# A change to a kernel

A Trainium2 kernel in raw Bass. Each change is traced through the code before it is run; then its result is given, and at the end why.

## The inputs

From the reference program:

~~~python
kernel_name = 'mk_early_fusion_d1_tok_img768_r4_ad33c6'
~~~

The reference program's inputs, by name, type and shape:

~~~text
x: float32 [4, 3, 64, 64]
txt: float32 [4, 128, 192]
L0_tok_W0: float32 [64, 48]
L0_tok_b0: float32 [64]
L0_tok_W1: float32 [64, 192]
L0_tok_b1: float32 [64]
L0_tok_W2: float32 [64, 768]
L0_tok_b2: float32 [64]
L0_tok_Wf: float32 [192, 192]
L0_tok_bf: float32 [192]
L0_tok_idx0: int32 [4096]
L0_tok_idx1: int32 [1024]
L0_tok_idx2: int32 [256]
L0_attn_in_proj_w: float32 [384, 192]
L0_attn_conv_w: float32 [192, 1, 4]
L0_attn_conv_b: float32 [192]
L0_attn_dt_w: float32 [192, 192]
L0_attn_dt_b: float32 [192]
L0_attn_B_w: float32 [16, 192]
L0_attn_C_w: float32 [16, 192]
L0_attn_A_log: float32 [192, 16]
L0_attn_D_param: float32 [192]
L0_attn_out_w: float32 [192, 192]
L0_attn_ln_g: float32 [192]
L0_attn_ln_b: float32 [192]
L0_ffn_Wr: float32 [8, 192]
L0_ffn_Wi: float32 [8, 768, 192]
L0_ffn_bi: float32 [8, 768]
L0_ffn_Wo: float32 [8, 192, 768]
L0_ffn_bo: float32 [8, 192]
~~~

## The kernel

This version passes the check below. Parts that the changes do not touch are left out, as marked.

~~~python
from contextlib import ExitStack
import concourse.bass as bass
import numpy as np
from concourse import mybir
F32 = mybir.dt.float32
BF16 = mybir.dt.bfloat16
I32 = mybir.dt.int32
U32 = mybir.dt.uint32
ALU = mybir.AluOpType
ACT = mybir.ActivationFunctionType
AX_X = mybir.AxisListType.X
P = 128
NB = 4
C = 192
CB = C - P
NJ = 3
L = NJ * P
NT = NJ * NB
# ... lines 19 to 21 left out
N_IMG = 256
G0, G1, G2 = 32, 8, 2
S = 16
K = 4
U = 2 * L
E = 8
F = 768
FC = F // P
FH = F // 2
W_UA, W_UB, W_BI = 0, F, F + FH
W_DN = W_BI + FC
W_E = W_DN + FC * C + 2
# ... lines 34 to 39 left out
TOPK = 2
CW = C + CB
XW = CW + TOPK
# ... lines 43 to 49 stand in the diff
HALF = (P - 1) / 2
LOG1P_SCALE = 0.0051261021233726485
LOG1P_PAIRS = [(-2.32946677, 0.4346165), (-0.08503787, 3.2738333), (-1.43055841, 2.7158022), (1.00917879, 1.1116931)]
C_ID = 0
C_ROW = C_ID + P
C_NEG = C_ROW + 2 * S
C_E8 = C_NEG + 2
# ... lines 57 to 64 stand in the diff
T_HI = T_LO + P * TOPK * NT
T_TOK = T_HI + MT * TOPK * NT
T_UP = T_TOK + TOPK * NT
T_ONE = T_UP + P
N_TAB = T_ONE + P
H_W, H_CB, H_DTB, H_D, H_A = 0, 4, 5, 6, 7
N_CH = H_A + S
def constants():
    c = np.zeros((P, N_CST + N_TAB // 2), np.float32)
    c[:, C_ID:C_ID + P] = np.eye(P)
# ... lines 75 to 78 left out
        c[64 * pair + S:64 * pair + 3 * S, C_NEG] = -1
        c[64 * pair + 2 * S:64 * pair + 3 * S, C_NEG + 1] = -1
    c[:, C_E8:C_E8 + E] = np.arange(E)
# ... lines 82 to 88 stand in the diff
    return c
def routing_table():
    t = np.zeros((P, N_TAB), np.float32)
    t[:, T_LO:T_HI] = np.repeat(np.arange(P) - HALF, TOPK * NT)
    t[:, T_HI:T_TOK] = P * np.repeat(np.arange(MT), TOPK * NT)
    j, b = np.divmod(np.arange(NT), NB)
    t[:, T_TOK:T_UP] = np.tile(NJ * b + j + 1, TOPK)
    t[:, T_UP:T_ONE] = np.triu(np.ones((P, P)), 1)
    t[:, T_ONE:] = 1
    return (t.view(np.uint32) >> 16).astype(np.uint16).view(np.float32)
def interpolation(n_in, copies):
    pos = np.clip((np.arange(N_IMG) + 0.5) * (n_in / N_IMG) - 0.5, 0, n_in - 1)
# ... lines 101 to 109 left out
def build(nc, d, out):
    with ExitStack() as ctx:
        def sb(name, shape, dt=F32):
            return ctx.enter_context(nc.sbuf_tensor(name, shape, dt))
        def sem(name):
            return ctx.enter_context(nc.semaphore(name))
        cst = sb("cst", [P, N_CST])
# ... lines 117 to 136 left out
        bo = sb("bo", [P, C])
        w_all = sb("w_all", [P, E * W_E])
        h_tok = sb("h_tok", [P, NJ, NB, C])
        xn = sb("xn", [P, NJ, NB, C + E])
        x_cm = sb("x_cm", [P, NT * XF])
        u_cm = sb("u_cm", [P, 6 * L])
        z_cm = sb("z_cm", [P, 6 * L])
        dt_cm = sb("dt_cm", [P, 6 * L])
        dtu_cm = sb("dtu_cm", [P, 6 * L])
# ... lines 146 to 165 left out
        ends = sb("ends", [P, 1 + E])
# ... lines 167 to 169 left out
        tok_in = sb("tok_in", [P, MT], I32)
        tok_row = sb("tok_row", [P, MT], I32)
        texi = sb("texi", [1, MT], I32)
# ... lines 173 to 216 left out
        below, all_ones = tab[:, T_UP:T_ONE], tab[:, T_ONE:N_TAB]
        tables = decay[:, :, :].rearrange("p a c -> p (a c)")
        used = 0
        def table(parts, *dims):
            nonlocal used
            size = int(np.prod(dims))
            t = tables[0:parts, used:used + size]
            used += size
            if len(dims) == 1:
                return t
            names = "abc"[:len(dims)]
            return t.rearrange(f"p ({' '.join(names)}) -> p {' '.join(names)}", **dict(zip(names, dims)))
        idf = table(P, NT, TOPK)
# ... lines 230 to 246 stand in the diff
        xf = x_cm[:, 0:NT * XF].rearrange("p (t c) -> p t c", t=NT)
# ... lines 248 to 254 stand in the diff
        ps = ctx.enter_context(nc.psum_tensor("ps", [P, 8, 512], F32))
        def q3(t):
            return t.rearrange("p (q n) -> p q n", q=6)
# ... lines 258 to 265 stand in the diff
        ld_tok = sem("ld_tok")
        ld_in = sem("ld_in")
        ld_mix = sem("ld_mix")
# ... lines 269 to 344 left out
        shift_rdy = sem("shift_rdy")
        top_step = sem("top_step")
        route = sem("route")
# ... lines 348 to 353 stand in the diff
        h_final = sem("h_final")
        x_sent = sem("x_sent")
        xin_l = [sem(f"xin_l{q}") for q in range(NX)]
        xe_ps = sem("xe_ps")
        xe_rdy = sem("xe_rdy")
        up_rdy = sem("up_weights")
        dn_rdy = sem("down_weights")
        up_ps = sem("up_ps")
        hid_rdy = sem("hid_rdy")
# ... lines 363 to 370 stand in the diff
        NORMS = [(0, 2), (0, 0), (0, 1), (1, 0), (2, 0), (1, 1), (2, 1), (1, 2), (2, 2)]
        WARM = {"input weights": 10, "coarse levels": 2, "fine patches": 2, "patches": 7, "normed rows": 7, "convolution": 2,
                "first step": 10, "last rows": 11, "slots": 20, "bias rows": 1, "first tile": 4}
        STEPS = NJ * S
# ... lines 375 to 420 left out
        def expert_loop(eng, step):
            for i in range(NX):
                step(i, i)
            with eng.Fori(1, (MT - 2) // NX) as m:
                for q in range(NX):
                    step(m * NX + q, q)
            for i in range(NX * ((MT - 2) // NX), MT):
                step(i, i % NX)
        def is_at_least(i, n):
            return not isinstance(i, int) or i >= n
        def is_below(i, n):
            return not isinstance(i, int) or i < n
        ROUTE_CNT = 4
# ... lines 434 to 442 stand in the diff
            sp.dma_start(h_tok[:, 2, :, :], d["txt"].rearrange("b p c -> p b c")).then_inc(h_ready, 16)
            sp.dma_start(cst[:, :], d["cst"][:, 0:N_CST]).then_inc(ld_cst, 16)
            sp.dma_start(ip_a[:, :], d["ip_a"]).then_inc(ld_in, 16)
            for half in range(2):
                sp.dma_start(ip_b[CB * half:CB * half + CB, :], d["ip_b"]).then_inc(ld_in, 16)
            for dst, src in ((chan[:, :, :], d["chan"]), (w1T, d["w1T"]), (w2T, d["w2T"]), (w0T, d["w0T"]),
                             (b12[:, :], d["b12"]), (b0[:, :], d["b0"]), (wf_hi, d["wf_hi"]), (wf_lo, d["wf_lo"]),
                             (i12[0:64, :], d["i1"][0:64, 0:N_IMG]), (i12[64:80, :], d["i2"][0:16, 0:N_IMG])):
                sp.dma_start(dst, src).then_inc(ld_tok, 16)
            sp.dma_start(dw[:, :, :], d["dw"]).then_inc(ld_tok, 16)
            for dst, src in ((bc[:, :, 0:3 * S], d["bc"][:, :, 0, 0:3 * S]), (bc[:, :, 3 * S:4 * S], d["bc"][:, :, 1, 0:S]),
                             (ow[:, :, 0:C], d["ow"]), (wr[:, :, :], d["wr"]), (bo[:, :], d["bo"])):
                sp.dma_start(dst, src).then_inc(ld_mix, 16)
            by_channel = d["ln_gb"].rearrange("o g c -> c o g")
            for k in range(2):
                sp.dma_start(gb_c[:, 0, k:k + 1], by_channel[0:P, :, k]).then_inc(ld_mix, 16)
                for half in range(2):
                    sp.dma_start(gb_c[CB * half:CB * half + CB, 1, k:k + 1], by_channel[P:C, :, k]).then_inc(ld_mix, 16)
            sp.dma_start(ln_gb[:, :, :], d["ln_gb"].to_broadcast([P, 2, C])).then_inc(ld_mix, 16)
            def store_bc(n):
                sp.wait_ge(bc_copied, n + 1)
# ... lines 464 to 471 left out
            def broadcast_row(dst, row, signal):
                sp.dma_start(dst[:, 0:4 * P], bc_dram[row:row + 1, :].to_broadcast([P, 4 * P])).then_inc(signal, 16)
# ... lines 474 to 477 left out
            def broadcast_c(at):
                r = at % RING
                if at >= RING:
                    sp.wait_ge(hc_rdy, at - RING + 1)
                broadcast_row(c_sb[r], 2 * S * (at // S) + S + at % S, c_ready[r])
            def broadcast_b(at):
                if at >= 6:
                    sp.wait_ge(pool_driven, pool_drives(at - 6))
                broadcast_row(b_wide_sb, 2 * S * (at // S) + at % S, b_ready)
            def load_expert(e, piece, pieces):
                w = W_E // pieces
# ... lines 489 to 500 stand in the diff
            sp.wait_ge(bc_stored, 16 * 4)
            for at in range(RING):
                broadcast_c(at)
            broadcast_b(5)
            loaded = 0
            for at in range(RING, STEPS):
# ... lines 507 to 509 left out
                if at == S - 2:
                    sp.wait_ge(bc_stored, 16 * 8)
# ... lines 512 to 515 left out
                if at == S:
                    sp.wait_ge(xt_ready, 6)
                    sp.wait_ge(dtu_rdy, 3)
                if at == 2 * S + 7:
                    sp.wait_ge(summed, 2 * S + 1)
                    sp.dma_start(u_cm[:, 0:N_TAB // 2], d["cst"][:, N_CST:N_CST + N_TAB // 2]).then_inc(ld_tab, 16)
# ... lines 522 to 524 left out
            assert loaded == len(loads)
            sp.wait_ge(summed, STEPS)
            for e in range(E - LATE, E - 1):
                load_expert(e, 0, 1)
            send_rows(2)
            sp.wait_ge(route, ROUTE_GATES)
            for j in range(NJ):
# ... lines 532 to 543 stand in the diff
            def gather(dst, table, col, signal):
                pool.indirect_dma_start(dst, None, d[table], bass.IndirectOffsetOnAxis(
                    ap=gidx[:, col:col + 1].bitcast(U32), axis=0)).then_inc(signal, 16)
# ... lines 547 to 553 left out
            def add_shift(n):
                pool.wait_ge(xn_ready, n + 1)
                nc.gpsimd.tensor_tensor(h_tok[:, JS[n], :, :], h_tok[:, JS[n], :, :],
                                        ln_gb[:, 1:2, :].to_broadcast([P, NB, C]), ALU.add).then_inc(hb_rdy, 1)
# ... lines 558 to 578 left out
            for at in range(STEPS - 1):
# ... lines 580 to 586 left out
                nc.gpsimd.tensor_tensor(segments(hcs[at % 2]), inner(states[at % 2]), segments(c_sb[at % RING]),
                                        ALU.mult).then_inc(hc_rdy, 1)
# ... lines 589 to 595 stand in the diff
            def refill(i):
                pool.wait_ge(xe_ps, i - NX + 1)
                pool.wait_ge(gate_rdy, i - NX + 1)
# ... lines 599 to 616 stand in the diff
            def coarse_transposes():
                pe.wait_ge(rearr, 1)
# ... lines 619 to 637 left out
            def token_rows(n, bank, at):
                for i in range(2):
                    o = ps[:, bank, at + 4 * E * i:at + 4 * E * i + 4 * E]
                    for half in range(2):
                        b = 2 * half + i
                        nc.tensor.matmul(o[:, 2 * E * half:2 * E * half + 2 * E], xt_a[:, P * b:P * b + P], w_rt[:, 0, :],
                                         start=(half == 0), stop=False, skip_group_check=True)
                    mm = nc.tensor.matmul(o, xt_b[:, P * i:P * i + P], w_two[:, :, :].rearrange("p h e -> p (h e)"),
                                          start=False, stop=True, skip_group_check=True)
                mm.then_inc(rows_ps, 1)
# ... lines 648 to 763 left out
            def two(o):
# ... lines 765 to 794 left out
            def keep_warm(n, bank):
                for _ in range(n):
                    nc.tensor.matmul(ps[:, bank, 0:256], ident, cst[:, 0:256], start=True, stop=True)
# ... lines 798 to 856 left out
            def sum_states(at):
# ... lines 858 to 861 left out
                nc.tensor.matmul(sums[:, 0:4 * P], ident, hcs[at % 2][:, 0:4 * P], start=False, stop=at % S == S - 1,
                                 skip_group_check=True)
# ... lines 864 to 886 left out
            def out_projection(j, i):
                if i == 0:
                    pe.wait_ge(y_step, j + 1)
                for b in (i, 2 + i):
                    nc.tensor.matmul(attn_rows(j, b), y3[:, b, P * j:P * j + P], ow[:, 0, :], start=False, stop=False,
                                     skip_group_check=True)
# ... lines 893 to 898 left out
            def filler(n=1, bank=7):
                for _ in range(n):
                    nc.tensor.matmul(ps[:, bank, 256:512], ident, cst[:, 0:256], start=False, stop=True,
                                     skip_group_check=True)
# ... lines 903 to 964 left out
            pe.wait_ge(route, ROUTE_CNT)
            rank = ps[:, 6, 0:E * (NT + 1)]
            nc.tensor.matmul(rank, all_ones, run, start=True, stop=False, skip_group_check=True)
            nc.tensor.matmul(rank.rearrange("p (e t) -> p e t", e=E)[:, :, 0:NT], below, cnt[:, :, 1:NT + 1],
                             start=False, stop=True, skip_group_check=True).then_inc(cnt_ps, 1)
            keep_warm(WARM["slots"], 7)
            for k in (1, 0):
                pe.wait_ge(route, ROUTE_LO[1 - k])
                for t in range(NT * k, NT * k + NT):
                    mm = nc.tensor.matmul(ps[:, 7, 0:(2 + k) * MT].rearrange("p (w m) -> p w m", m=MT), at_lo[:, :, t],
# ... lines 975 to 987 stand in the diff
                                          bo[32 * b:32 * b + E, :], start=True, stop=True)
                mm.then_inc(bo_ps, 1)
            for b in range(NB):
                if b >= 2:
                    pe.wait_ge(bo_ps, NB + b - 1)
# ... lines 993 to 999 stand in the diff
                if is_at_least(i, 2):
                    pe.wait_ge(xe_rdy, i - 1)
                for c in range(2):
                    mm = nc.tensor.transpose(ps[:, p, P * c:P * c + P], x_in[:, q, P * c:P * c + P], ident)
                mm.then_inc(xe_ps, 1)
            def up_ready(i):
# ... lines 1006 to 1012 stand in the diff
                    mm = nc.tensor.matmul(ps[:, 2 + 2 * p + f // 3, P * (f % 3):P * (f % 3) + P],
                                          w[:, W_UA + P * f:W_UA + P * f + P], xe[:, p, 0:P],
                                          start=first and f % 3 == 0, stop=not first, skip_group_check=True)
                return mm
            def up_high(i, p, first):
                w = w_now[p]
                for f in range(FC // 2):
                    for half in range(2):
                        r = slice(CB * half, CB * half + CB)
                        mm = nc.tensor.matmul(ps[:, 2 + 2 * p + half, P * f:P * f + P],
                                              w[r, W_UB + P * f:W_UB + P * f + P], xe[r, p, P:2 * P],
# ... lines 1024 to 1034 stand in the diff
            pe.wait_ge(h_final, 1)
            x_transposed(0, 0)
            pe.wait_ge(h_final, NB)
            up_ready(0)
# ... lines 1039 to 1060 stand in the diff
        @block.scalar
        def _(act):
            def coarse_order():
                act.wait_ge(gath12, 16 * (G2 + G1))
                nc.scalar.activation(r1.rearrange("p (b d c) -> p d b c", b=NB, d=G1),
                                     g1.rearrange("p d (b c) -> p d b c", b=NB), ACT.Copy).then_inc(rearr, 1)
            def load_table(func):
                nc.scalar.activation(warm_act[:, :], cst[:, C_EPS:C_EPS + 1], func)
# ... lines 1069 to 1078 left out
            def coarse_levels():
                act.wait_ge(ld_tok, 16 * N_TOK)
                act.wait_ge(coarse_ps, 3)
                nc.scalar.activation(y12t[0:64, :], ps[0:EMB, 0, 0:256], ACT.Identity, bias=b12[0:64, 0:1]).then_inc(coarse_sb, 1)
                nc.scalar.activation(y12t[64:128, 0:64], ps[EMB:2 * EMB, 1, 0:64], ACT.Identity, bias=b12[64:128, 0:1]).then_inc(coarse_sb, 1)
# ... lines 1084 to 1088 left out
            def out_weights_transposed():
                act.wait_ge(owt_ps, 1)
                nc.scalar.activation(owt_a, ps[:, 7, 0:C], ACT.Copy)
                nc.scalar.activation(owt_b, ps[0:CB, 7, 256:256 + C], ACT.Copy).then_inc(owt_rdy, 1)
            def token_rows(n, bank, at):
                act.wait_ge(rows_ps, n + 1)
                o = ps[:, bank, at:at + 2 * E * NB].rearrange("p (i h e) -> p h i e", i=2, h=2)
                nc.scalar.activation(p1[:, NB * JS[n]:NB * JS[n] + NB, :].rearrange("p (h i) e -> p h i e", h=2),
                                     o[:, :, :, 0:E], ACT.Copy)
                nc.scalar.activation(xn[:, JS[n], :, C:C + E].rearrange("p (h i) e -> p h i e", h=2), o[:, :, :, E:2 * E],
                                     ACT.Copy).then_inc(rows_rdy, 1)
# ... lines 1100 to 1108 left out
            def patch_order(jt):
                act.wait_ge(gath0[jt], 16 * GROUP)
                nc.scalar.activation(
                    r0[:, 192 * jt:192 * jt + 192].rearrange("p (b k c) -> p k b c", b=NB, k=GROUP),
                    g0[:, GROUP * jt:GROUP * jt + GROUP, :].rearrange("p k (b c) -> p k b c", b=NB),
                    ACT.Copy).then_inc(rearr, 1)
            def patches_transposed(jt):
                act.wait_ge(patch_ps, jt + 1)
                nc.scalar.activation(t0[:, 512 * jt:512 * jt + 512], ps[0:48, patch_bank(jt)[0], :], ACT.Copy).then_inc(patch_sb, 1)
            def fine_level(jt):
# ... lines 1119 to 1121 left out
                nc.scalar.activation(ycat_lo[0:EMB, :], ps[0:EMB, patch_bank(jt)[1], :], ACT.Identity,
                                     bias=b0[:, 0:1]).then_inc(fine_sb, 1)
# ... lines 1124 to 1161 left out
            def convolved_part(n, g):
                act.wait_ge(conv_step, 8 * n + K * (g + 1))
                nc.scalar.activation(run_of(u3, n)[g], run_of(y3, n)[g], ACT.Silu,
                                     bias=chan[:, g, H_CB:H_CB + 1]).then_inc(u_ready, 1)
# ... lines 1166 to 1168 left out
            def absolute(n, g):
                act.wait_ge(dt_ps, 2 * n + g + 1)
                nc.scalar.activation(run_of(dt3, n)[g], dt_bank(n)[g], ACT.Abs,
                                     bias=chan[:, g, H_DTB:H_DTB + 1]).then_inc(abs_rdy, 1)
            def linear(n, g):
                nc.scalar.activation(run_of(dtu3, n)[g], dt_bank(n)[g], ACT.Relu,
                                     bias=chan[:, g, H_DTB:H_DTB + 1]).then_inc(linear_rdy, 1)
# ... lines 1176 to 1185 left out
            def squares_of(n, start=0, stop=len(LOG1P_PAIRS)):
# ... lines 1187 to 1189 left out
                for i in range(start, stop):
                    nc.scalar.activation(packed(squares[i], n, 6), dt3[:, :, RUNS[n][0]:RUNS[n][1]], ACT.Square,
                                         bias=cst[:, C_LOG + i:C_LOG + i + 1]).then_inc(square_rdy, 1)
# ... lines 1193 to 1216 left out
            for g in range(2):
                ins = nc.scalar.activation(diag[:, g, :], ident, ACT.Copy, scale=chan[:, g, H_D:H_D + 1])
# ... lines 1219 to 1272 left out
            def router_rows(j):
                act.wait_ge(shift_rdy, j + 1)
                for t in range(NB * j, NB * j + NB):
                    ins = nc.scalar.activation(xf[:, t, 0:C], h_tok[:, j, t - NB * j, :], ACT.Identity,
                                               bias=shift[:, t:t + 1], scale=rstd[:, 2, t:t + 1])
# ... lines 1278 to 1335 left out
            act.wait_ge(route, ROUTE_EXP)
# ... lines 1337 to 1340 left out
            nc.scalar.activation(gate_t, ps[:, 6, 0:NJ * P], ACT.Copy).then_inc(gt_rdy, 1)
            def hidden(i, p):
                act.wait_ge(up_ps, i + 1)
                if is_at_least(i, 2):
                    act.wait_ge(down_ps, i - 1)
                for f in range(FC):
# ... lines 1347 to 1364 stand in the diff
            v = nc.vector
            dve.wait_ge(ld_cst, 16)
            v.memset(ones_p, 1.0).then_inc(ones_set, 1)
            v.memset(ycat_lo[EMB:EMB + 1, :], 1.0).then_inc(dve_set, 1)
            v.memset(x3[:, :, 0:K - 1], 0.0).then_inc(dve_set, 1)
            def scan_constants():
                rows = cst[:, C_ROW:C_ROW + 2 * S].rearrange("p (u s) -> p u s", u=2)
                v.tensor_copy(pick[:, 0:2, :, :].rearrange("p u s c -> p (u s) c"),
                              cst[:, C_ROW:C_ROW + 2 * S].rearrange("p (n o) -> p n o", o=1)
                              .to_broadcast([P, 2 * S, P])).then_inc(dve_set, 1)
# ... lines 1375 to 1379 left out
                for r in range(RING):
                    ins = v.memset(segments(decay[:, r, :])[:, :, 0:2], 0.0)
                ins.then_inc(dve_set, 1)
            groups = 0
            inverses = 0
            def means(src, first=0):
                nonlocal groups
                norm, j = NORMS[groups]
                for b in range(first, NB):
                    ins = v.bn_stats(stats[:, b, :], src[b])
                ins.then_inc(ln_step, 1)
                groups += 1
                dve.wait_ge(ln_step, groups - groups // (3 + 2 * NJ - 1))
                for b in range(NB):
                    ins = v.bn_aggr(mv[:, norm, NB * j + b, :], stats[:, b, :])
                ins.then_inc(mean_rdy, 1)
# ... lines 1396 to 1406 left out
            def router_weights():
# ... lines 1408 to 1415 left out
                v.tensor_tensor(w_rt[:, :, E:2 * E], w_rt[:, :, 0:E], wide_e(gb_c[:, :, 0]), ALU.mult).then_inc(w_rt_step, 1)
                v.tensor_tensor(w_b[:, :, :], w_rt[:, :, 0:E], wide_e(gb_c[:, :, 1]), ALU.mult).then_inc(w_rt_step, 1)
                v.memset(w_two[:, :, :], 0.0).then_inc(w_rt_step, 1)
                dve.wait_ge(w_rt_step, 4)
                for half in range(2):
                    rows = slice(CB * half, CB * half + CB)
                    v.tensor_copy(w_two[rows, half, :], w_rt[rows, 1, :]).then_inc(w_rt_step, 1)
            def input_scores():
                dve.wait_ge(rows_rdy, NJ)
                v.tensor_tensor(p1[:, :, :], p1[:, :, :], std[:, 0, :].rearrange("p (t o) -> p t o", o=1)
                                .to_broadcast([P, NT, E]), ALU.mult).then_inc(p1_step, 1)
# ... lines 1427 to 1429 left out
            def input_means(n):
                if n == 1:
                    dve.wait_ge(fused_ps, 1)
                    o = patch_bank(0)[2]
                    rows = [ps[:, o + b // 2, C * (b % 2):C * (b % 2) + C] for b in range(NB)]
                    for b in range(2):
                        ins = v.bn_stats(stats[:, b, :], rows[b])
# ... lines 1437 to 1445 left out
            def input_norm(n):
                j = JS[n]
                inverse()
                for b in range(NB):
                    ins = normalise(0, xn[:, j, b, 0:C], h_tok[:, j, b, :], NB * j + b)
# ... lines 1451 to 1467 left out
            def split(n):
                lo, hi = RUNS[n]
                part = b_parts[:, :, lo:hi]
                rows, low = packed(bc_rows, n, 2), packed(rest, n, 2)
# ... lines 1472 to 1555 left out
            def residual(j):
                dve.wait_ge(attn_ps, j + 1)
                means([attn_rows(j, b)[:, 0:C] for b in range(NB)])
                for b in range(NB):
                    ins = normed_rows(j, b)
# ... lines 1561 to 1574 left out
            def new_h(j):
                for b in range(NB):
                    t = NB * j + b
                    ins = v.scalar_tensor_tensor(h_tok[:, j, b, :], rr(b), rstd[:, 1, t:t + 1], h_tok[:, j, b, :],
# ... lines 1579 to 1587 left out
            def largest(j):
                for t in range(NB * j, NB * j + NB):
                    ins = v.max(top_v[:, t, :], logit[:, t, :])
                ins.then_inc(top_step, 1)
                dve.wait_ge(top_step, 2 * j + 1)
            def its_experts(j):
                for t in range(NB * j, NB * j + NB):
                    ins = v.max_index(top_i[:, t, :], top_v[:, t, :], logit[:, t, :])
# ... lines 1596 to 1602 left out
            for at in range(STEPS):
# ... lines 1604 to 1617 left out
                else:
# ... lines 1619 to 1622 left out
                    elif s == 8:
                        if n == 1:
                            dve.wait_ge(hb_rdy, NJ)
# ... lines 1626 to 1637 left out
            v.memset(cnt[:, :, 0:1], 0.0).then_inc(dve_set, 1)
            v.memset(ends[:, 0:1], -HALF).then_inc(dve_set, 1)
            dve.wait_ge(attn_ps, NJ)
            for b in (0, 2):
                ins = v.bn_stats(stats[:, b, :], attn_rows(2, b)[:, 0:C])
            ins.then_inc(half_step, 1)
            dve.wait_ge(half_step, 1)
            for b in (0, 2):
                ins = v.bn_aggr(mv[:, 1, 2 * NB + b, :], stats[:, b, :])
            ins.then_inc(half_step, 1)
            dve.wait_ge(half_step, 2)
            for b in (0, 2):
                ins = normed_rows(2, b)
            ins.then_inc(rr_rdy, 1)
            v.memset(gate_e8, 0.0).then_inc(dve_set, 1)
            dve.wait_ge(attn_ps, NJ + 1)
            for b in (1, 3):
                ins = v.bn_stats(stats[:, b, :], attn_rows(2, b)[:, 0:C])
            ins.then_inc(half_step, 1)
            dve.wait_ge(half_step, 3)
            for b in (1, 3):
                ins = v.bn_aggr(mv[:, 1, 2 * NB + b, :], stats[:, b, :])
            ins.then_inc(mean_rdy, 1)
# ... lines 1661 to 1667 left out
            at_r = 0
            def rt(ins):
                nonlocal at_r
                at_r += 1
                ins.then_inc(route, 1)
                dve.wait_ge(route, at_r)
            def over_e(a):
                return a.rearrange("p (t o) -> p t o", o=1).to_broadcast([P, NT, E])
            dve.wait_ge(top_step, 2 * NJ)
            rt(v.tensor_copy(idf[:, :, :], top_i[:, :, 0:TOPK]))
            e8 = cst[:, C_E8:C_E8 + E].rearrange("p (k t e) -> p k t e", k=1, t=1).to_broadcast([P, TOPK, NT, E])
# ... lines 1679 to 1685 stand in the diff
            for b in (1, 3):
                ins = normed_rows(2, b)
            ins.then_inc(rr_rdy, 1)
            dve.wait_ge(rr_rdy, NJ + 1)
            new_h(2)
            rt(v.tensor_tensor(gtmp[:, 1, :], top_v[:, :, 1], top_v[:, :, 0], ALU.subtract))
            dve.wait_ge(cnt_ps, 1)
            rank = ps[:, 6, 0:E * (NT + 1)].rearrange("p (e t) -> p e t", e=E)
            total = rank[:, :, NT]
# ... lines 1695 to 1702 stand in the diff
            rt(v.tensor_tensor(pos_k[:, :, :, :], hot[:, :, :, :],
                               pos[:, :, :].rearrange("p (o t) e -> p o t e", o=1).to_broadcast([P, TOPK, NT, E]), ALU.mult))
            rt(v.tensor_reduce(slot_f, pos_k[:, :, :, :].rearrange("p k t e -> p (k t) e"), AX_X, ALU.add))
            rt(v.tensor_scalar(slot_hi, slot_f, TO_TILE, -TO_TILE, ALU.add, ALU.add))
            rt(v.tensor_tensor(slot_lo, slot_f, slot_hi, ALU.subtract))
            gate_0 = xf[:, :, C]
            dve.wait_ge(gate_e, 1)
            rt(v.tensor_scalar(gtmp[:, 1, :], gtmp[:, 0, :], 1.0, None, ALU.add))
            rt(v.reciprocal(gate_0, gtmp[:, 1, :]))
            rt(v.tensor_tensor(gate_1[:, :], gtmp[:, 0, :], gate_0, ALU.mult))
            rt(v.tensor_tensor(xf[:, :, C + 1], gate_1[:, :], gate_0, ALU.subtract))
            assert at_r == ROUTE_GATES, at_r
            dve.wait_ge(ld_tab, 16)
            rt(v.tensor_tensor(what[:, 2, :, :], slot_hi.rearrange("p (o t) -> p o t", o=1)
                               .to_broadcast([P, MT, TOPK * NT]), iota_hi, ALU.is_equal))
            v.tensor_scalar(what[:, 0, :, :], what[:, 2, :, :], cst[:, C_P:C_P + 1], None, ALU.mult).then_inc(route, 1)
            v.tensor_tensor(what[:, 1, :, :], what[:, 2, :, :], tile_no.to_broadcast([P, MT, TOPK * NT]), ALU.mult)\
                .then_inc(route, 1)
            at_r += 2
            for k in (1, 0):
                half = slice(NT * k, NT * k + NT)
                at_r += 1
# ... lines 1725 to 1752 stand in the diff
                if is_at_least(i, 2):
                    dve.wait_ge(down_ps, i - 1)
                v.tensor_copy(w_now[p][:, W_DN:W_E], w_all[:, bass.ds(e * W_E + W_DN, W_E - W_DN)]).then_inc(dn_rdy, 1)
            def tokens(i, p):
                dve.wait_ge(xe_ps, i + 1)
                if is_at_least(i, 2):
                    dve.wait_ge(up_ps, i - 1)
                v.tensor_copy(xe[:, p, :], ps[:, p, 0:2 * P]).then_inc(xe_rdy, 1)
            def gates(i, q):
# ... lines 1762 to 1792 stand in the diff
    import concourse.bacc as _bacc
    from concourse import mybir as _mybir
# ... lines 1795 to 1801 left out
    def chunks(w):
        return _np.stack([w[0:128], cat([w[128:192], w[128:192]])], axis=1)
# ... lines 1804 to 1844 left out
~~~

## The check

Each version is built for the chip and then run in the instruction-level simulator with its race detector on. The run must end, and the outputs must be finite and agree with the reference within bounds. A version can fail by a data race, a semaphore race, a deadlock, NaN or inf, wrong values, a read of memory that it has not written, or a refusal by the build. The simulator fills memory that was never written with NaN and refuses most reads of bytes that still belong to an earlier tile.

## Change 1, to the kernel above

~~~diff
--- before.py
+++ after.py
@@ -43,7 +43,6 @@
 XF = C + TOPK
 NTOK = NB * L
 NX = 4
-AHEAD = 6
 MT = (TOPK * NTOK + E * (P - 1)) // P
 EPS = 1e-5
 TO_TILE = 1.5 * 2.0 ** 30
@@ -57,8 +56,8 @@
 C_MASK = C_E8 + E
 C_TILE = C_MASK + E * (NT + 1)
 C_P = C_TILE + MT
-C_PAD = C_P + 1
-C_EPS = C_PAD + 1
+C_ORD = C_P + 1
+C_EPS = C_ORD + NT
 C_LOG = C_EPS + 1
 N_CST = C_LOG + len(LOG1P_PAIRS)
 T_LO = 0
@@ -82,7 +81,7 @@
     c[:, C_MASK:C_MASK + E * (NT + 1)] = (np.arange(E * (NT + 1)) % (NT + 1) != 0)
     c[:, C_TILE:C_TILE + MT] = P * np.arange(MT) - HALF
     c[:, C_P] = np.arange(P)
-    c[:, C_PAD] = P + NTOK + np.arange(P)
+    c[:, C_ORD:C_ORD + NT] = P * np.arange(1, 1 + NT) + np.arange(P)[:, None]
     c[:, C_EPS] = EPS
     c[:, C_LOG:N_CST] = [a for a, _ in LOG1P_PAIRS]
     c[:, N_CST:] = routing_table()
@@ -230,17 +229,23 @@
         found = table(P, 3, MT)
         row_1 = table(P, MT)
         pad_at = table(P, MT)
+        free_sum = table(P, E)
+        free_step = table(P, E)
+        free_own = table(P, E)
+        not_in = table(P, E, NT)
+        free_at = table(P, MT)
         hot = table(P, TOPK, NT, E)
         pos = table(P, NT, E)
         pos_k = table(P, TOPK, NT, E)
         slot_f = table(P, TOPK * NT)
-        tcmp = table(1, MT, E)
-        tex = table(1, MT)
+        tcmp = table(P, MT, E)
+        tex = table(P, MT)
         small = b_parts[:, :, :].rearrange("p a n -> p (a n)")
         cnt = small[:, 0:E * (NT + 1)].rearrange("p (e t) -> p e t", e=E)
         run = small[:, E * (NT + 1):2 * E * (NT + 1)]
         slot_lo = small[:, 256:256 + TOPK * NT]
         slot_hi = small[:, 320:320 + TOPK * NT]
+        all_before = small[:, 384:384 + E * NT].rearrange("p (e t) -> p e t", e=E)
         flat = pick[:, :, :, :].rearrange("p u s c -> p (u s c)")
         at_lo = flat[:, 0:P * TOPK * NT].rearrange("p (s t) -> p s t", s=P)
         what = flat[:, P * TOPK * NT:(P + 3 * MT) * TOPK * NT].rearrange("p (w m t) -> p w m t", w=3, m=MT)
@@ -248,7 +253,7 @@
         x_in = dt_cm[:, 0:NX * XW].rearrange("p (n c) -> p n c", n=NX)
         xe = u_cm[:, 512:1024].rearrange("p (n c) -> p n c", n=2)
         hid = [u_cm[:, 1024:1792], z_cm[:, 0:F]]
-        y_out = u_cm[:, 1792:1792 + 2 * C].rearrange("p (n c) -> p n c", n=2)
+        y_out = dtu_cm[:, 0:NX * C].rearrange("p (n c) -> p n c", n=NX)
         w_now = [x_cm[:, 0:W_E], y_cm[:, 0:W_E]]
         gate_e8 = z_cm[:, 1536:1920].rearrange("p (t e) -> p t e", t=NT)
         gate_t = z_cm[:, 1920:2304]
@@ -258,8 +263,8 @@
         u3, z3, dt3, dtu3, y3 = (q3(t[:, 0:6 * L]) for t in (u_cm, z_cm, dt_cm, dtu_cm, y_cm))
         x3 = q3(x_cm[:, 0:6 * (L + K - 1)])
         ident = cst[:, C_ID:C_ID + P]
-        x_dram = nc.dram_tensor("x_dram", [NTOK, XW], F32, kind="Internal").ap()
-        sum_dram = nc.dram_tensor("sum_dram", [NTOK + P, C], F32, kind="Internal").ap()
+        x_dram = nc.dram_tensor("x_dram", [1 + NTOK, XW], F32, kind="Internal").ap()
+        out_rows = out.rearrange("b l c -> (b l) c")
         bc_dram = nc.dram_tensor("bc_dram", [NJ * 2 * S, NB * P], F32, kind="Internal").ap()
         ld_idx = sem("ld_idx")
         ld_cst = sem("ld_cst")
@@ -348,6 +353,7 @@
         gate_e = sem("gate_e")
         cnt_ps = sem("cnt_ps")
         tok_ps = sem("tok_ps")
+        free_ps = sem("free_ps")
         gt_ps = sem("gt_ps")
         gt_rdy = sem("gt_rdy")
         bo_ps = sem("bo_ps")
@@ -363,8 +369,7 @@
         down_ps = sem("down_ps")
         y_rdy = sem("y_rdy")
         y_sent = sem("y_sent")
-        sum_set = sem("sum_set")
-        out_st = sem("out_st")
+        h_sent = sem("h_sent")
         N_TOK, N_IN, N_MIX = 11, 3, 12
         JS = [2, 0, 1]
         RUNS = [(2 * P + K - 1, L), (0, P), (P, 2 * P + K - 1)]
@@ -434,9 +439,9 @@
         ROUTE_EXP = 10
         ROUTE_GATES = 18
         ROUTE_LO = (22, 23)
-        ROUTE_E8 = 25
-        ROUTE_TOKENS = 28
-        ROUTE_SCALES = 30
+        ROUTE_BEFORE = 24
+        ROUTE_E8 = 26
+        ROUTE_TOKENS = 33
         @block.sync
         def _(sp):
             sp.dma_start(gidx[:, :], d["gidx"]).then_inc(ld_idx, 16)
@@ -489,12 +494,14 @@
                 at = W_E * e + w * piece
                 sp.dma_start(w_all[:, at:at + w], d["w_all"][:, at:at + w]).then_inc(ld_exp, 16)
             def x_rows(j, c0, c1):
-                return x_dram.rearrange("(b j p) c -> j p b c", b=NB, j=NJ)[j, :, :, c0:c1]
+                return x_dram[1:1 + NTOK, :].rearrange("(p b j) c -> j p b c", b=NB, j=NJ)[j, :, :, c0:c1]
             def send_rows(j):
                 sp.wait_ge(xf_rdy, j + 1)
                 sp.dma_start(x_rows(j, 0, C), xf[:, NB * j:NB * j + NB, 0:C]).then_inc(x_sent, 16)
             def send_gates(j):
                 sp.dma_start(x_rows(j, C, XW), xf[:, NB * j:NB * j + NB, P:XF]).then_inc(x_sent, 16)
+            sp.dma_start(x_dram[0:1, 0:C], d["bo"][E:E + 1, :]).then_inc(x_sent, 16)
+            sp.dma_start(x_dram[0:1, C:XW], d["bo"][E + 1:E + 2, 0:XW - C]).then_inc(x_sent, 16)
             loads = [(e, p) for e in (*range(E - LATE), E - 1) for p in range(PIECES)]
             store_bc(0)
             store_bc(1)
@@ -532,12 +539,10 @@
                 send_gates(j)
             sp.wait_ge(h_final, NB + 2)
             for j in range(NJ):
-                sp.dma_start(sum_dram[0:NTOK, :].rearrange("(b j p) c -> j p b c", b=NB, j=NJ)[j], h_tok[:, j, :, :])\
-                    .then_inc(sum_set, 16)
+                sp.dma_start(out_rows.rearrange("(b j p) c -> j p b c", b=NB, j=NJ)[j], h_tok[:, j, :, :])\
+                    .then_inc(h_sent, 16)
+            sp.wait_ge(h_sent, 16 * NJ)
             sp.wait_ge(y_sent, 16 * MT)
-            for b in range(NB):
-                sp.dma_start(out[b], sum_dram[L * b:L * b + L, :]).then_inc(out_st, 16)
-            sp.wait_ge(out_st, 16 * NB)
         @block.gpsimd
         def _(pool):
             pool.wait_ge(ld_idx, 16)
@@ -589,7 +594,7 @@
                 if by_pool(at + RING):
                     pool_drive(at + RING)
             pool.wait_ge(route, ROUTE_TOKENS)
-            pool.wait_ge(x_sent, 16 * 2 * NJ)
+            pool.wait_ge(x_sent, 16 * (2 * NJ + 2))
             def fetch(i):
                 pool.indirect_dma_start(x_in[:, i % NX, :], None, x_dram, bass.IndirectOffsetOnAxis(
                     ap=tok_in[:, i:i + 1].bitcast(U32), axis=0)).then_inc(xin_l[i % NX], 16)
@@ -599,18 +604,16 @@
                 fetch(i)
             for i in range(NX):
                 fetch(i)
-            for i in range(NX, AHEAD):
-                refill(i)
             for i in range(MT):
-                if i + AHEAD < MT:
-                    refill(i + AHEAD)
+                if i + NX < MT:
+                    refill(i + NX)
                 pool.wait_ge(y_rdy, i + 1)
                 if i:
                     pool.wait_ge(y_sent, 16 * i)
                 else:
-                    pool.wait_ge(sum_set, 16 * NJ)
-                pool.indirect_dma_start(sum_dram, bass.IndirectOffsetOnAxis(
-                    ap=tok_row[:, i:i + 1].bitcast(U32), axis=0), y_out[:, i % 2, :], None,
+                    pool.wait_ge(h_sent, 16 * NJ)
+                pool.indirect_dma_start(out_rows, bass.IndirectOffsetOnAxis(
+                    ap=tok_row[:, i:i + 1].bitcast(U32), axis=0), y_out[:, i % NX, :], None,
                     compute_op=ALU.add).then_inc(y_sent, 16)
         @block.tensor
         def _(pe):
@@ -975,13 +978,17 @@
                                           what[:, 0:2 + k, :, t], start=(t == NT), stop=(t == NT - 1),
                                           skip_group_check=True)
             mm.then_inc(tok_ps, 1)
+            pe.wait_ge(route, ROUTE_BEFORE)
+            nc.tensor.matmul(ps[:, 6, NJ * P:NJ * P + E * NT], all_ones, all_before.rearrange("p e t -> p (e t)"),
+                             start=True, stop=True, skip_group_check=True).then_inc(free_ps, 1)
             pe.wait_ge(route, ROUTE_E8)
             for j in range(NJ):
                 mm = nc.tensor.transpose(ps[:, 6, P * j:P * j + P],
                                          gate_e8[:, NB * j:NB * j + NB, :].rearrange("p t e -> p (t e)"), ident)
             mm.then_inc(gt_ps, 1)
             pe.wait_ge(gt_rdy, 1)
-            keep_warm(WARM["bias rows"], 6)
+            pe.wait_ge(route, ROUTE_TOKENS)
+            keep_warm(WARM["bias rows"], 7)
             for b in range(NB):
                 for j in range(2):
                     mm = nc.tensor.matmul(ps[:, b, 256 * j:256 * j + C], gate_t[32 * b:32 * b + E, P * j:P * j + P],
@@ -993,7 +1000,7 @@
                 nc.tensor.matmul(ps[:, 4 + b % 2, 256 * (b // 2):256 * (b // 2) + C],
                                  gate_t[32 * b:32 * b + E, 2 * P:3 * P], bo[32 * b:32 * b + E, :],
                                  start=True, stop=True).then_inc(bo_ps, 1)
-            keep_warm(WARM["first tile"], 6)
+            keep_warm(WARM["first tile"], 7)
             def x_transposed(i, q):
                 p = q % 2
                 pe.wait_ge(xin_l[q], 16 * (i // NX + 1) if isinstance(i, int) else (i - q) * (16 // NX) + 16)
@@ -1006,7 +1013,7 @@
                 pe.wait_ge(xe_rdy, i + 1)
                 pe.wait_ge(up_rdy, i + 1)
                 if is_at_least(i, 2):
-                    pe.wait_ge(hid_rdy, i - 1)
+                    pe.wait_ge(hid_rdy, 2 * i - 2)
             def up_low(i, p, first):
                 w = w_now[p]
                 for f in range(FC):
@@ -1024,11 +1031,13 @@
                                               start=first and f == 0, stop=not first, skip_group_check=True)
                 return mm
             def down(i, p):
-                pe.wait_ge(hid_rdy, i + 1)
+                pe.wait_ge(hid_rdy, 2 * i + 1)
                 pe.wait_ge(dn_rdy, i + 1)
                 if is_at_least(i, 2):
                     pe.wait_ge(y_rdy, i - 1)
                 for f in range(FC):
+                    if f == FC // 2:
+                        pe.wait_ge(hid_rdy, 2 * i + 2)
                     mm = nc.tensor.matmul(ps[:, 6 + p, 0:C], hid[p][:, P * f:P * f + P],
                                           w_now[p][:, W_DN + C * f:W_DN + C * f + C], start=(f == 0), stop=(f == FC - 1))
                 mm.then_inc(down_ps, 1)
@@ -1039,22 +1048,21 @@
             up_low(0, 0, True)
             x_transposed(1, 1)
             up_high(0, 0, False).then_inc(up_ps, 1)
-            x_transposed(2, 2)
             pe.wait_ge(h_final, NB + 2)
             def expert_tile(i, q):
                 if q % 2 == 0:
                     if is_below(i, MT - 2):
                         up_ready(i + 1)
                         up_low(i + 1, 1, True)
+                        x_transposed(i + 2, (q + 2) % NX)
+                    down(i, 0)
+                    if is_below(i, MT - 2):
                         up_high(i + 1, 1, False).then_inc(up_ps, 1)
                         up_ready(i + 2)
                         up_high(i + 2, 0, True)
                         up_low(i + 2, 0, False).then_inc(up_ps, 1)
                     if is_below(i, MT - 3):
                         x_transposed(i + 3, (q + 3) % NX)
-                    down(i, 0)
-                    if is_below(i, MT - 4):
-                        x_transposed(i + 4, q)
                 else:
                     down(i, 1)
             expert_loop(pe, expert_tile)
@@ -1347,18 +1355,22 @@
                     ins = nc.scalar.activation(hid[p][:, P * f:P * f + P],
                                                ps[:, 2 + 2 * p + f // 3, P * (f % 3):P * (f % 3) + P],
                                                ACT.Gelu, bias=w_now[p][:, W_BI + f:W_BI + f + 1])
-                ins.then_inc(hid_rdy, 1)
+                    if f % (FC // 2) == FC // 2 - 1:
+                        ins.then_inc(hid_rdy, 1)
             hidden(0, 0)
             def expert_tile(i, q):
                 p = q % 2
-                if is_below(i, MT - 1):
-                    hidden(i + 1, 1 - p)
                 act.wait_ge(down_ps, i + 1)
-                if is_at_least(i, 2):
-                    act.wait_ge(y_sent, 16 * (i - 1))
+                if is_at_least(i, NX):
+                    act.wait_ge(y_sent, 16 * (i - NX + 1))
                 act.wait_ge(gate_rdy, i + 1)
-                nc.scalar.activation(y_out[:, p, :], ps[:, 6 + p, 0:C], ACT.Copy,
+                nc.scalar.activation(y_out[:, q, :], ps[:, 6 + p, 0:C], ACT.Copy,
                                      scale=gate_q[:, bass.ds(i, 1)]).then_inc(y_rdy, 1)
+                if p == 0:
+                    if is_below(i, MT - 1):
+                        hidden(i + 1, 1)
+                    if is_below(i, MT - 2):
+                        hidden(i + 2, 0)
             expert_loop(act, expert_tile)
         @block.vector
         def _(dve):
@@ -1679,7 +1691,8 @@
             rt(v.tensor_tensor(hot[:, :, :, :], idf[:, :, :].rearrange("p t (k o) -> p k t o", o=1)
                                .to_broadcast([P, TOPK, NT, E]), e8, ALU.is_equal))
             dve.wait_ge(dve_set, 10)
-            rt(v.tensor_tensor(cnt[:, :, 1:NT + 1].rearrange("p e t -> p t e"), hot[:, 0, :, :], hot[:, 1, :, :], ALU.add))
+            one, two = (hot[:, k, :, :].rearrange("p (j b) e -> p j b e", j=NJ) for k in range(TOPK))
+            rt(v.tensor_tensor(cnt[:, :, 1:NT + 1].rearrange("p e (b j) -> p j b e", b=NB), one, two, ALU.add))
             rt(v.tensor_tensor_scan(run, cst[:, C_MASK:C_MASK + E * (NT + 1)], cnt[:, :, :].rearrange("p e t -> p (e t)"),
                                     0.0, ALU.mult, ALU.add))
             assert at_r == ROUTE_CNT
@@ -1695,8 +1708,10 @@
             rt(v.tensor_scalar(raised[:, :], total, HALF, TO_TILE, ALU.add, ALU.add))
             rt(v.tensor_scalar(whole[:, :], raised[:, :], -TO_TILE, None, ALU.add))
             rt(v.tensor_tensor_scan(ends[:, 1:1 + E], ones_e[:, :], whole[:, :], -HALF, ALU.mult, ALU.add))
-            rt(v.tensor_tensor(pos[:, :, :], rank[:, :, 0:NT].rearrange("p e t -> p t e"),
-                               ends[:, 0:E].rearrange("p (o e) -> p o e", o=1).to_broadcast([P, NT, E]), ALU.add))
+            rt(v.tensor_tensor(pos[:, :, :].rearrange("p (j b) e -> p j b e", j=NJ),
+                               rank[:, :, 0:NT].rearrange("p e (b j) -> p j b e", b=NB),
+                               ends[:, 0:E].rearrange("p (j b e) -> p j b e", j=1, b=1).to_broadcast([P, NJ, NB, E]),
+                               ALU.add))
             row_shift(2)
             rt(v.tensor_tensor(gtmp[:, 0, :], gtmp[:, 1, :], rstd[:, 2, :], ALU.mult))
             assert at_r == ROUTE_EXP, at_r
@@ -1725,28 +1740,46 @@
                 assert at_r == ROUTE_LO[1 - k], at_r
                 v.tensor_tensor(at_lo[:, :, half], slot_lo[:, half].rearrange("p (o t) -> p o t", o=1)
                                 .to_broadcast([P, P, NT]), iota_lo[:, :, half], ALU.is_equal).then_inc(route, 1)
+            row_no = cst[:, C_ORD:C_ORD + NT].rearrange("p (o t) -> p o t", o=1).to_broadcast([P, E, NT])
+            rt(v.scalar_tensor_tensor(all_before, rank[:, :, 0:NT], float(P), row_no, ALU.add, ALU.is_equal))
+            assert at_r == ROUTE_BEFORE, at_r
             v.tensor_tensor(pos_k[:, 0, :, :], hot[:, 0, :, :], gate_0.rearrange("p (t o) -> p t o", o=1)
                             .to_broadcast([P, NT, E]), ALU.mult)
             rt(v.tensor_tensor(pos_k[:, 1, :, :], hot[:, 1, :, :], over_e(gate_1[:, :]), ALU.mult))
             rt(v.tensor_tensor(gate_e8[:, :, 0:E], pos_k[:, 0, :, :], pos_k[:, 1, :, :], ALU.add))
             assert at_r == ROUTE_E8, at_r
-            dve.wait_ge(tok_ps, 1)
-            rt(v.tensor_copy(found[:, :, :], ps[:, 7, 0:3 * MT].rearrange("p (w m) -> p w m", w=3)))
-            rt(v.scalar_tensor_tensor(row_1, found[:, 1, :], float(P), found[:, 0, :], ALU.mult, ALU.add))
-            rt(v.tensor_scalar(tok_in[:, :], row_1, float(-P), 0.0, ALU.add, ALU.max))
-            assert at_r == ROUTE_TOKENS, at_r
-            rt(v.tensor_scalar(pad_at, row_1, 0.0, cst[:, C_PAD:C_PAD + 1], ALU.is_equal, ALU.mult))
-            rt(v.scalar_tensor_tensor(tok_row[:, :], row_1, float(-P), pad_at, ALU.add, ALU.add))
-            assert at_r == ROUTE_SCALES, at_r
-            t31 = cst[0:1, C_TILE:C_TILE + MT].rearrange("p (m o) -> p m o", o=1).to_broadcast([1, MT, E])
-            rt(v.tensor_tensor(tcmp[:, :, :], ends[0:1, 1:1 + E].rearrange("p (o e) -> p o e", o=1).to_broadcast([1, MT, E]),
+            t31 = cst[:, C_TILE:C_TILE + MT].rearrange("p (m o) -> p m o", o=1).to_broadcast([P, MT, E])
+            rt(v.tensor_tensor(tcmp[:, :, :], ends[:, 1:1 + E].rearrange("p (o e) -> p o e", o=1).to_broadcast([P, MT, E]),
                                t31, ALU.is_le))
             rt(v.tensor_reduce(tex[:, :], tcmp[:, :, :], AX_X, ALU.add))
-            rt(v.tensor_scalar(texi[:, :], tex[:, :], float(E - 1), None, ALU.min))
+            rt(v.tensor_scalar(texi[:, :], tex[0:1, :], float(E - 1), None, ALU.min))
+            rt(v.scalar_tensor_tensor(not_in, cnt[:, :, 1:NT + 1], 0.0, row_no, ALU.is_equal, ALU.mult))
+            rt(v.tensor_reduce(free_own, not_in, AX_X, ALU.max))
+            dve.wait_ge(tok_ps, 1)
+            seat = ps[:, 7, 0:3 * MT].rearrange("p (w m) -> p w m", w=3)
+            rt(v.tensor_copy(found[:, :, :], seat))
+            rt(v.scalar_tensor_tensor(tok_in[:, :], found[:, 0, :], float(NT), found[:, 1, :], ALU.mult, ALU.add))
+            assert at_r == ROUTE_TOKENS, at_r
+            def token_rows():
+                dve.wait_ge(free_ps, 1)
+                rt(v.tensor_reduce(free_sum, ps[:, 6, NJ * P:NJ * P + E * NT].rearrange("p (e t) -> p e t", e=E),
+                                   AX_X, ALU.add))
+                rt(v.tensor_scalar(free_sum, free_sum, float(P - 1), None, ALU.add))
+                rt(v.scalar_tensor_tensor(free_sum, free_own, 0.0, free_sum, ALU.is_equal, ALU.mult))
+                rt(v.tensor_tensor(free_own, free_own, free_sum, ALU.add))
+                rt(v.tensor_tensor(free_step[:, 0:E - 1], free_own[:, 1:E], free_own[:, 0:E - 1], ALU.subtract))
+                rt(v.tensor_tensor(tcmp[:, :, 0:E - 1], tcmp[:, :, 0:E - 1],
+                                   free_step[:, 0:E - 1].rearrange("p (o e) -> p o e", o=1).to_broadcast([P, MT, E - 1]),
+                                   ALU.mult))
+                rt(v.tensor_reduce(free_at, tcmp[:, :, 0:E - 1], AX_X, ALU.add))
+                rt(v.tensor_scalar(pad_at, found[:, 1, :], 0.0, None, ALU.is_equal))
+                rt(v.scalar_tensor_tensor(pad_at, free_at, free_own[:, 0:1], pad_at, ALU.add, ALU.mult))
+                rt(v.scalar_tensor_tensor(row_1, found[:, 1, :], float(P), found[:, 0, :], ALU.mult, ALU.add))
+                rt(v.scalar_tensor_tensor(tok_row[:, :], row_1, float(-P), pad_at, ALU.add, ALU.add))
             def up_weights(i, p):
                 e = dve.value_load(texi[0:1, bass.ds(i, 1)], min_val=0, max_val=E - 1)
                 if is_at_least(i, 2):
-                    dve.wait_ge(hid_rdy, i - 1)
+                    dve.wait_ge(hid_rdy, 2 * i - 2)
                 v.tensor_copy(w_now[p][:, 0:W_DN], w_all[:, bass.ds(e * W_E, W_DN)]).then_inc(up_rdy, 1)
             def down_weights(i, p):
                 e = dve.value_load(texi[0:1, bass.ds(i, 1)], min_val=0, max_val=E - 1)
@@ -1762,31 +1795,32 @@
                 v.scalar_tensor_tensor(gate_q[:, bass.ds(i, 1)], x_in[:, q, CW + 1:XW], found[:, 2, bass.ds(i, 1)],
                                        x_in[:, q, CW:CW + 1], ALU.mult, ALU.add).then_inc(gate_rdy, 1)
             dve.wait_ge(ld_exp, 16 * (PIECES * (E - LATE + 1) + LATE - 1))
-            dve.wait_ge(x_sent, 16 * 2 * NJ)
+            dve.wait_ge(x_sent, 16 * (2 * NJ + 2))
             up_weights(0, 0)
             for b in range(NB):
                 dve.wait_ge(bo_ps, b + 1)
                 v.tensor_tensor(h_tok[:, 0:2, b, :], h_tok[:, 0:2, b, :],
                                 ps[:, b, :].rearrange("p (j c) -> p j c", j=2)[:, :, 0:C], ALU.add).then_inc(h_final, 1)
+            token_rows()
             tokens(0, 0)
             gates(0, 0)
             dve.wait_ge(bo_ps, 2 * NB)
             for h in range(2):
                 v.tensor_tensor(h_tok[:, 2, 2 * h:2 * h + 2, :], h_tok[:, 2, 2 * h:2 * h + 2, :],
                                 ps[:, 4:6, 256 * h:256 * h + C], ALU.add).then_inc(h_final, 1)
-            def entered(i, q):
-                tokens(i, q % 2)
-                gates(i, q)
-                up_weights(i, q % 2)
-            entered(1, 1)
+            up_weights(1, 1)
+            tokens(1, 1)
+            gates(1, 1)
             down_weights(0, 0)
-            entered(2, 2)
-            down_weights(1, 1)
             def expert_tile(i, q):
-                if is_below(i, MT - 3):
-                    entered(i + 3, (q + 3) % NX)
+                p = q % 2
                 if is_below(i, MT - 2):
-                    down_weights(i + 2, q % 2)
+                    up_weights(i + 2, p)
+                if is_below(i, MT - 1):
+                    down_weights(i + 1, 1 - p)
+                if is_below(i, MT - 2):
+                    tokens(i + 2, p)
+                    gates(i + 2, (q + 2) % NX)
             expert_loop(dve, expert_tile)
 def kernel(**x):
     import numpy as _np
~~~

### Trace

1. Hunks, in the diff's order.
 - Constants: `AHEAD` goes; `C_PAD` becomes the `NT`-wide `C_ORD`.
 - Tables: `free_sum`, `free_step`, `free_own`, `not_in`, `free_at`; `tcmp` and `tex` on all partitions; `all_before` in `small`.
 - `y_out` moves to `dtu_cm`, four slots.
 - DRAM: `x_dram` gains row 0; `sum_dram` gives way to `out_rows`.
 - Semaphores: `free_ps` and `h_sent` come; `sum_set` and `out_st` go. New route marks 24, 26, 33.
 - SP: partition-major `x_rows`, two row-0 DMAs, direct stores to `out`.
 - Pool: `x_sent` total, refill distance 4, scatter target.
 - PE: count matmul in bank 6, warmers in bank 7, new tile order.
 - ACT: two `hid_rdy` increments per tile, new order.
 - DVE: (b j) rank order, free rows, new order.

2. Sizes. NT=12, MT=(3072+1016)//128=31, XW=258. `C_ORD` is [128,12], matching the assignment. The extra tables take 8+8+8+96+31=151 fp32 columns. `tcmp` and `tex` already counted their full free size. The total size of `decay` is left out, and the growth is small. `all_before` ends at column 480 of `small`, after `slot_hi` at 344.

3. Route counts. Gates end at 18; `what` gives 19, 20, 21; the halves give 22, 23; `all_before` gives 24. The second `pos_k` is 25 and `gate_e8` is 26. Then `tcmp` 27, `tex` 28, `texi` 29, `not_in` 30, `free_own` 31, `found` 32, `tok_in` 33. All marks agree.

4. Does the gathered row match? `x_rows` puts token (b,j,p) at 1+12p+3b+j. `found[0]` is p and `found[1]` is 3b+j+1, so `found0*12+found1` gives the same number, at most 1536 in a tensor of 1537 rows. An empty seat gives row 0. Row 0 comes from `d["bo"][E]` and `[E+1]`; 192 and 66 columns fill 258. Its gate must be zero. `bo` is used only in rows 32b to 32b+8, so rows 8 and 9 are padding; the host lines that fill them are left out. Those two DMAs are inside the total 16*(2*NJ+2)=128 that Pool and DVE await, so no partial count is used in printed lines.

5. Does the rank order stay consistent? `cnt` is written as `p e (b j) -> p j b e`, and `pos` is read back through the same permutation, so slot numbers are unique per token. Operands have at most three free dimensions with equal shapes. `row_no` is 128(1+t)+p, with t=3b+j, which is the output row plus 128.

6. Can an empty seat collide with a real row in one accumulating scatter? The Trainium skill's DMA page says duplicate indices in one accumulate lose all but one addend. `free_own` is the largest row+128 on this partition that the expert does not take, so it differs between partitions and from all real rows of that expert. If the partition has none, `all_before` matters. `rank + 128 == row_no` means every earlier token is in the expert. Summed over partitions and t, the count is the first missing index plus one. Adding 127 gives that index plus 128. Duplicates there carry zero and no real row. The telescoped `free_step` sum plus `free_own[:, 0]` selects the tile's expert; a tile past the end selects expert 7. Subtracting P leaves a row in 0..1535, since the count is at least 1. For real seats `pad_at` is 0 and `tok_row` is 128(3b+j)+p.

7. Bank 6. The count matmul writes columns 384:480 after route 24, when DVE's last `rank` read has completed through `rt`. Transposes then use 0:384, and ACT copies these after `gt_ps`. DVE reads 384:480 in `token_rows`, after four `bo_ps`, hence after `gt_rdy`. Does PE write bank 6 meanwhile? The warmers now use 7, and `down(0)` waits `dn_rdy` 1, which DVE issues after `token_rows`. Bank 7's seats are read by route 32, and PE waits for 33 before warming there. No collision is left. `all_ones` sits in u_cm columns 1984:2048; `xe` and `hid[0]` end at 1792.

8. `tok_row` is written late. Pool's scatter waits `y_rdy`; ACT had waited `gate_rdy` 1; DVE raises that after `token_rows`, each step closed by `rt`. `out` is ordered too: scatter 0 waits `h_sent` 48, and each later one waits `16 * i` on `y_sent`.

9. `hid_rdy`. FC//2=3, so increments follow f=2 and f=5. `down(i)` reads f 0..2 after 2i+1 and f 3..5 after 2i+2. `up_ready(i)` and `up_weights(i)` wait 2i-2, meaning hidden(i-2) complete: for i=2, value 2. PSUM banks, biases and weights are all free then.

10. Start of the pipeline. PE: xT(0), up_low(0), xT(1), up_high(0). Tile 0: `up_ready(1)`, up_low(1), xT(2) with xe_rdy 1, down(0), up_high(1), up(2), xT(3). DVE has done up 1, tokens 1, down weights 0, so down(0) proceeds. DVE tile 0 needs hid_rdy 2, xe_ps 3 and up_ps 1, all produced before PE's `up_ready(2)`. ACT: hidden(0), y(0) on down_ps 1, hidden(1) on up_ps 2, hidden(2) on up_ps 3 and down_ps 1, then y(1). PE's down(1) comes after up(2). No cycle.

11. Middle, i=8. `up_ready(9)` uses DVE tile 7. xT(10) needs refill(10), at Pool iteration 6, which needs y through tile 5. down(8) needs dn_rdy 9 from DVE tile 7 and y_rdy 7. `up_ready(10)` needs DVE tile 8: hid_rdy 18 (hidden 8), down_ps 8, xe_ps 11, up_ps 9. hidden(8) is issued in ACT tile 6. xT(11) needs refill(11) at iteration 7, after y(6). Each is earlier than its user. The register form for xT(10) has i'-q'=8 and waits 32+16=48, the third fill of slot 2.

12. End. The loop covers tiles 4..27; 28, 29, 30 are unrolled. Tile 28: up(29), xT(30), up(30), and `is_below(28, 28)` stops xT(31). DVE and ACT stop at 30 likewise. Pool refills to 30.

13. `y_out` slot q is rewritten at tile i after `y_sent` 16(i-3), which covers tile i-4, and Pool reads `i % NX`. `dtu_cm`'s printed users belong to the scan; hidden aliases cannot be judged. x_in slots wait `xe_ps` and `gate_rdy` of tile i-4.

14. Nothing printed fails. The riskiest new access is the accumulating scatter into `out` with computed empty-seat rows; `free_own` keeps them off real rows, and `h_sent` and `y_sent` order it. The residual risk is in left-out lines: zero rows of `bo`, the size of `decay`, aliases of `dtu_cm`. The forecast is a pass.

Verdict before the run: it passes the check (chance of passing: 85 in 100).

### Result

The version passed the check. It also gave the right result on a Trainium2 chip.

## Why change 1 passed

A near version failed with a data race:

~~~text
RaceCondition: Single-core race (core 0)
WRITE(z_cm) without proper synchronization with prior op READ(z_cm) which is PE instruction #646, but this WRITE is only synchronized with PE instructions through #600.
Prior Instruction I-1854 :  PE Matmult out=[dt.float32@ps_set+3072:[[4096, 128], [1, 128]]] in=[dt.float32@cst_set:[[323, 128], [1, 128]], dt.float32@z_cm_set+1536:[[2304, 128], [1, 128]]] start_tensor_calc=True stop_tensor_calc=True is_transpose=True tile_size=(128, 128) tile_position=(0, 0) 
[cut]
~~~

From that version to this one (the hunks that bear on the fault; 9 others are left out):

~~~diff
--- before.py
+++ after.py
@@ -981,4 +982,5 @@
             nc.tensor.matmul(ps[:, 6, NJ * P:NJ * P + E * NT], all_ones, all_before.rearrange("p e t -> p (e t)"),
                              start=True, stop=True, skip_group_check=True).then_inc(free_ps, 1)
+            pe.wait_ge(route, ROUTE_E8)
             for j in range(NJ):
                 mm = nc.tensor.transpose(ps[:, 6, P * j:P * j + P],
~~~

The most fragile place is the PE stretch where the count matmul was inserted. That matmul waits only for `ROUTE_BEFORE`, 24. The transposes behind it read `gate_e8`, which DVE finishes with the increment to 26. What holds is `pe.wait_ge(route, ROUTE_E8)` directly before the transposes, together with `ROUTE_E8 = 26`, recounted for the added `all_before` step.

The near version lacked that wait. Its transposes followed the count matmul with 24 as the last route value awaited. The message names PE #646, a transpose reading `z_cm_set+1536` and writing `ps_set+3072`. Column 1536 is the start of `gate_e8`, and 3072 is 6 × 512, so it is the j=0 transpose into bank 6. The unordered write to `z_cm` is not named; it is likely DVE's `gate_e8[:, :, 0:E]` add. The rule comes from the message: a write needs an order with the earlier read. The skill's overview page says likewise that engines run in parallel and meet only through semaphores. The kernel before change 1 already had this wait, with the value 25.

Elsewhere, `pe.wait_ge(route, ROUTE_TOKENS)` keeps bank 7 warmers behind DVE's seat read, and `h_sent` then `y_sent` order every write to `out`.

The trace in hindsight. Steps 3 and 7 came closest to the deciding place. Step 3 counted `gate_e8` to 26, but step 7 passed over the transposes with "Transposes then use 0:384" and checked only the bank, without quoting the wait that makes the read safe. The loop values in steps 10 to 12 recount correctly.

Steps 2, 4 and 13 left doubts that rested on unprinted lines: the size of `decay`, the contents of the two `bo` rows, and the aliases of `dtu_cm`. The build and the simulator run settle these for the checked input, and the chip separately gave the right result.

To carry over. When a matmul with its own earlier semaphore mark is inserted before existing PE reads, check that those reads still have their own wait, and that its constant is recounted for each added increment.
